# A change to a kernel

A Trainium2 kernel in raw Bass. Each change is traced through the code before it is run; then its result is given, and at the end why.

## The inputs

From the reference program:

~~~python
kernel_name = 'mk_decoder_postln_d4_seqx_r8_480f0d'
~~~

The reference program's inputs, by name, type and shape:

~~~text
x: float32 [8, 256, 256]
ctx_2048: float32 [8, 64, 256]
mask_BxS2_bk0: bool [8, 64]
L0_attn_W_qkv: float32 [768, 256]
L0_attn_b_qkv: float32 [768]
L0_attn_W_out: float32 [256, 256]
L0_attn_b_out: float32 [256]
L0_xattn_Wq: float32 [256, 256]
L0_xattn_bq: float32 [256]
L0_xattn_Wkv: float32 [256, 512]
L0_xattn_bkv: float32 [512]
L0_xattn_Wp: float32 [256, 256]
L0_xattn_bp: float32 [256]
L0_ffn_w1: float32 [704, 256]
L0_ffn_w2: float32 [704, 256]
L0_ffn_w3: float32 [256, 704]
L1_attn_w_qkv: float32 [5120, 256]
L1_attn_w_o: float32 [256, 2048]
L1_attn_q_norm_w: float32 [128]
L1_attn_q_norm_b: float32 [128]
L1_attn_k_norm_w: float32 [128]
L1_attn_k_norm_b: float32 [128]
L1_xattn_wq: float32 [256, 256]
L1_xattn_bq: float32 [256]
L1_xattn_wkv: float32 [512, 256]
L1_xattn_bkv: float32 [512]
L1_xattn_wp: float32 [256, 256]
L1_xattn_bp: float32 [256]
L1_ffn_w1: float32 [1024, 256]
L1_ffn_g1: float32 [256]
L1_ffn_w2: float32 [1024, 256]
L1_ffn_g2: float32 [256]
L1_ffn_w3: float32 [256, 1024]
L1_ffn_g3: float32 [1024]
L2_attn_Wq: float32 [256, 256]
L2_attn_Wk: float32 [256, 256]
L2_attn_Wv: float32 [256, 256]
L2_attn_Wo: float32 [256, 256]
L2_attn_rms_w: float32 [256]
L2_xattn_Wq: float32 [256, 256]
L2_xattn_Wg: float32 [256, 256]
L2_xattn_bg: float32 [256]
L2_xattn_Wkv: float32 [512, 256]
L2_xattn_Wo: float32 [256, 256]
L2_ffn_gate_w: float32 [1024, 256]
L2_ffn_gate_b: float32 [1024]
L2_ffn_val_w: float32 [1024, 256]
L2_ffn_val_b: float32 [1024]
L2_ffn_out_w: float32 [256, 1024]
L2_ffn_out_b: float32 [256]
L3_attn_Wq: float32 [256, 4096]
L3_attn_Wk: float32 [256, 512]
L3_attn_Wv: float32 [256, 512]
L3_attn_Wo: float32 [4096, 256]
L3_attn_q_norm_w: float32 [128]
L3_attn_k_norm_w: float32 [128]
L3_ffn_w_gate: float32 [1024, 256]
L3_ffn_w_up: float32 [1024, 256]
L3_ffn_w_down: float32 [256, 1024]
~~~

## The kernel

This version passes the check below. Parts that the changes do not touch are left out, as marked.

~~~python
from contextlib import ExitStack
import numpy as np
import concourse.bass as bass
from concourse import mybir
P = 128
SEQS = 8
TOK = 256
TT = TOK // P
DM = 256
KC = DM // P
CTX = 64
HEADS = 16
DH = DM // HEADS
PAD = 32
PCH = HEADS * PAD // P
WIDE = 128
F704, F1024 = 704, 1024
NEG = -1e30
MAGIC = 12582912.0
HALF_MAGIC = 1024.0
LN_EPS = 1e-5
F32 = mybir.dt.float32
BF16 = mybir.dt.bfloat16
F16 = mybir.dt.float16
U8 = mybir.dt.uint8
U32 = mybir.dt.uint32
ALU = mybir.AluOpType
# ... lines 28 to 34 stand in the diff
    ("L1A", [("wq", (KC, 2048)), ("wg", (KC, 2048)), ("wk", (KC, 512)), ("wv", (KC, 512)), ("wo", (16, DM)),
             ("gb", (4, WIDE)), ("gbs", (4, WIDE)), ("cs", (TT, 2, WIDE))]),
    ("L1X", [("wq", (KC, DM)), ("wp", (KC, DM)), ("wk", (KC, DM)), ("wv", (KC, DM)),
             ("bq", (KC,)), ("bk", (KC,)), ("bv", (DM,)), ("bp", (DM,)), ("hm", (HEADS // KC,)), ("um", (2,))]),
    ("L1F", [("w1", (KC, F1024)), ("w2", (KC, F1024)), ("w3", (8, DM)), ("g1", (DM,)), ("g2", (DM,)), ("g3", (F1024,))]),
    ("L2A", [("wqk", (KC, 512)), ("wv", (KC, DM)), ("wo", (PCH, DM)), ("rms", (PCH,)), ("cs", (TT, 2, DM)),
             ("qd", (HEADS,)), ("kd", (HEADS,)), ("dm", (HEADS, P)), ("hb", (P,))]),
    ("L2X", [("wq", (KC, DM)), ("wg", (KC, DM)), ("wk", (KC, DM)), ("wv", (KC, DM)), ("wo", (KC, DM)), ("bg", (DM,)),
             ("bd", (136,))]),
    ("L2F", [("w1", (KC, F1024)), ("w2", (KC, F1024)), ("w3", (8, DM)), ("b1", (F1024,)), ("b2", (F1024,)), ("b3", (DM,))]),
    ("L3A", [("wq", (KC, 4096)), ("wk", (KC, 512)), ("wv", (KC, 512)), ("wo", (32, DM)), ("gb", (4, WIDE)),
             ("gbs", (4, WIDE)), ("cs", (TT, 2, WIDE))]),
    ("L3X", [("cr", (SEQS, DM))]),
# ... lines 48 to 53 left out
    return sum(columns(s) for _, s in entries)
class Views(dict):
    def __init__(self, tile, entries):
        at = 0
# ... lines 58 to 66 left out
class Counted:
    def __init__(self, eng, own):
        self.eng, self.own, self.count = eng, own, {}
    def __call__(self, ins, sem=None, free=False):
        sem = self.own if sem is None else sem
        ins.then_inc(sem, 1)
        self.count[id(sem)] = self.count.get(id(sem), 0) + 1
        if not free:
            self.eng.wait_ge(sem, self.count[id(sem)])
class Core:
    def __init__(self, nc, ctx):
# ... lines 78 to 81 left out
        self.X = self.sb("X", [P, (SEQS + 2) * TT, DM])
        self.const = self.sb("const", [P, width(CONSTS)])
        self.k = Views(self.const, CONSTS)
        self.idb = self.sb("idb", [P, P], BF16)
        self.idh = self.sb("idh", [P, P], F16)
        self.causal = self.sb("causal_bf", [P, P], BF16)
# ... lines 88 to 92 left out
        self.Xc = self.sb("Xc", [P, TT, DM])
        self.XT = self.sb("XT", [P, KC, TOK])
        self.R = self.sb("R", [P, TT, DM])
        self.On = self.sb("On", [P, TT, DM])
        self.oT = self.sb("oT", [P, KC, TOK])
# ... lines 98 to 101 left out
        self.ps = ctx.enter_context(nc.psum_tensor("ps", [P, 8, 512], F32))
        self.loaded = [ctx.enter_context(nc.semaphore(f"loaded_{name}")) for name, _ in BLOBS]
    def sb(self, name, shape, dt=F32):
        return self.ctx.enter_context(self.nc.sbuf_tensor("s_" + name, shape, dt))
    def bank(self, n, dt=F32):
        b = self.ps[:, n, :]
        return b if dt is F32 else b.bitcast(dt)
class Sublayer:
    def __init__(self, core, n):
        self.core, self.nc = core, core.nc
# ... lines 112 to 115 left out
        self.loaded = core.loaded[n]
        (self.x_copied, self.xT_made, self.xT_ready, self.y_made, self.var_ready, self.rstd_ready,
         self.vec_step, self.on_ready, self.oT_made, self.oT_ready, self.y_read) = self.sem(
# ... lines 119 to 124 left out
    def sb(self, name, shape, dt=F32):
        return self.ctx.enter_context(self.nc.sbuf_tensor(f"{self.tag}_{name}", shape, dt))
    def sem(self, *names):
        new = [self.ctx.enter_context(self.nc.semaphore(f"{self.tag}_{name}")) for name in names]
        self.sems += new
        return new
    def clear(self):
        with self.nc.Block() as block:
            @block.gpsimd
            def _(pool):
                for s in self.sems:
                    pool.sem_clear(s)
# ... lines 137 to 139 left out
    def pe_turn_x(self, pe, bank=0, t=0):
        c = self.core
        pe.wait_ge(self.x_copied, t + 1)
# ... lines 143 to 147 left out
    def act_xT(self, a, bank=0, t=0):
        c = self.core
        a.wait_ge(self.xT_made, t + 1)
        a.copy(c.XT[:], c.bank(bank).rearrange("p (k t) -> p k t", k=KC)).then_inc(self.xT_ready, 1)
# ... lines 152 to 162 left out
    def pe_project_on(self, pe, w, bank=1, t=0, tiles=range(TT)):
# ... lines 164 to 168 left out
        if j == TT - 1:
            last.then_inc(self.y_made, 1)
    def act_oT(self, a, turn_bank=2, t=0):
        c = self.core
        a.wait_ge(self.oT_made, t + 1)
        a.copy(c.oT[:], c.bank(turn_bank).rearrange("p (k t) -> p k t", k=KC)).then_inc(self.oT_ready, 1)
    def vec_norm(self, v, i, bank, bias=None, apart=False):
        c = self.core
        e = v.eng
        e.wait_ge(self.y_made, 1)
# ... lines 179 to 181 left out
    def vec_norm_rest(self, v, i, bias=None):
# ... lines 183 to 187 left out
    def vec_norm_of(self, v, at):
        self.vec_norm_stats(v)
        self.vec_norm_scale(v, at)
    def vec_norm_stats(self, v):
# ... lines 192 to 198 left out
    def vec_norm_scale(self, v, at, t=0):
# ... lines 200 to 205 left out
    def vec_add_y(self, v, at, bank, bias, t=0):
        c = self.core
        v.eng.wait_ge(self.y_made, t + 1)
        v(v.eng.tensor_tensor(c.R[:], c.X[:, bass.ds(at * TT, TT), :], c.bank(bank).rearrange("p (j d) -> p j d", j=TT),
                              ALU.add), self.y_read)
        v(v.eng.tensor_tensor(c.R[:], c.R[:], over(bias, TT), ALU.add))
# ... lines 212 to 214 left out
            def _(pe):
                self.pe_turn_on(pe)
                self.pe_project_on(pe, w)
            @block.scalar
            def _(a):
                self.act_oT(a)
            @block.vector
            def _(eng):
                v = Counted(eng, self.vec_step)
                self.vec_add_y(v, SEQS, 1, bias)
                self.vec_norm_of(v, SEQS)
            @block.gpsimd
            def _(g):
                self.pool_rstd(g)
# ... lines 229 to 232 left out
            def _(eng):
                self.vec_norm_of(Counted(eng, self.vec_step), SEQS)
            @block.gpsimd
            def _(g):
                self.pool_rstd(g)
        self.clear()
    def pool_rstd(self, g, t=0):
        c = self.core
        g.wait_ge(self.var_ready, t + 1)
        g.tensor_tensor(c.rs[:], c.ve[:], c.mhalf[:, 0:TT], ALU.pow).then_inc(self.rstd_ready, 1)
def over(ap, n):
    return ap.rearrange("p (o d) -> p o d", o=1).broadcast_to([ap.shape[0], n, ap.shape[1]])
def spread(ap, n):
    return ap.rearrange("p (h o) -> p h o", o=1).broadcast_to([ap.shape[0], ap.shape[1], n])
def project(pe, out, lhs, rhs, n=KC):
    for k in range(n):
        last = pe.matmul(out, lhs(k), rhs(k), start=(k == 0), stop=(k == n - 1))
    return last
def causal_scores(pe, c, bank, q, k, K=slice(0, P)):
    for j in range(TT):
        lo = j * P
        out = bank[:, lo:lo + (j + 1) * P]
        pe.matmul(out, q[:, lo:lo + P], k[:, 0:(j + 1) * P], start=True, stop=False)
        last = pe.matmul(out[:, j * P:(j + 1) * P], c.idb[:], c.causal[:], start=False, stop=True)
    return last
def turn_probs(pe, out, p, ident):
    pe.transpose(out[:, 0:P], p[:, 0:P], ident)
    pe.transpose(out[:, P:2 * P], p[:, P:2 * P], ident)
# ... lines 261 to 462 stand in the diff
def quantize_heads(v, x, am, sc, inv, tmp):
    e = v.eng
    v(e.tensor_reduce(am, heads_of(x), AX.X, ALU.max, apply_absolute_value=True))
    v(e.tensor_scalar(sc, am, 1.0 / 127.0, 1e-8, ALU.mult, ALU.max))
    v(e.reciprocal(inv, sc))
    v(e.tensor_tensor(heads_of(tmp), heads_of(x), spread(inv, DH), ALU.mult))
    v(e.tensor_scalar(tmp, tmp, MAGIC, MAGIC, ALU.add, ALU.subtract))
def sublayer_l0_cross(core, n, prefetch):
    nc, c = core.nc, core
    KEYS = SEQS * CTX
    KT = KEYS // P
    ROWS = 4 * DH
    QCH = HEADS * ROWS // P
    with Sublayer(core, n) as S:
# ... lines 477 to 482 left out
        kT = S.sb("kT", [P, QCH, KEYS], BF16)
        qT = S.sb("qT", [P, 2, QCH, TOK], BF16)
        vT = S.sb("vT", [P, KC, KEYS])
        V = S.sb("V", [P, KT, DM], BF16)
# ... lines 487 to 493 left out
        nmx, nms = (S.sb(x, [P, 2, TT, HEADS]) for x in ("negmax", "negmax_scaled"))
        sm = S.sb("sums", [P, 2, TT, HEADS])
        ri = S.sb("rsums", [P, TT, HEADS])
        (mm_made, row_ready, turned, q_made, q_ready, qT_made, qT_ready, scores_made, max_ready, exp_ready, steps_ready,
         probs_turned, probs_ready, o_made, o_read, prep_act) = S.sem(
# ... lines 499 to 509 left out
        def pe_q(pe, j, t=0):
            pe.wait_ge(S.xT_ready, t + 1)
# ... lines 512 to 525 left out
        def act_take_q(a, b, j, t=0):
            a.wait_ge(qT_made, TT * t + j + 1)
            a.copy(qT[:, b, :, j * P:(j + 1) * P], rows_of(j)).then_inc(qT_ready, 1)
        with nc.Block() as block:
            @block.sync
            def _(sp):
                prefetch(sp)
            @block.gpsimd
            def _(g):
                g.memset(rq[:], 0.0).then_inc(prep_act, 1)
                g.memset(less[:], -HALF_MAGIC)
            @block.tensor
            def _(pe):
                pe.wait_ge(S.loaded, 16)
# ... lines 540 to 545 left out
                for t in range(KT):
# ... lines 547 to 549 left out
                    turn_rows(pe, 6 + t % 2, t % 2).then_inc(turned, 1)
                pe.wait_ge(row_ready, KT + 2)
                for t in range(KT):
                    for f in range(KC):
                        last = pe.transpose(c.bank(t)[:, f * P:(f + 1) * P], vT[:, f, t * P:(t + 1) * P], c.k["ident"])
                    last.then_inc(turned, 1)
                for f in range(KC):
                    pe.wait_ge(row_ready, KT + 3 + f)
                    pe.matmul(c.bank(4)[:, f * P:(f + 1) * P], vsb[:], c.k["ident"], start=True, stop=True).then_inc(turned, 1)
# ... lines 559 to 564 left out
            def _(a):
                for t in range(KT):
                    a.wait_ge(turned, t + 1)
                    a.copy(kT[:, :, t * P:(t + 1) * P], rows_of(6 + t % 2)).then_inc(qT_ready, 1)
# ... lines 569 to 572 left out
            def _(eng):
                v = Counted(eng, S.vec_step)
                eng.wait_ge(S.loaded, 16)
                eng.wait_ge(prep_act, 1)
                for t in range(KT):
# ... lines 578 to 582 left out
                    if t >= 2:
                        eng.wait_ge(turned, t - 1)
# ... lines 585 to 593 left out
                    v(eng.tensor_scalar(vT[:, f, :], c.bank(4 + f), w["bv"][:, f:f + 1], None, ALU.add))
# ... lines 595 to 617 left out
        U = TT * HEADS
        units = [(b, j, h) for b in range(SEQS) for j in range(TT) for h in range(HEADS)]
        SCORES = (4, 5, 2)
        with nc.Block() as block:
            @block.tensor
            def _(pe):
                def scores(u):
# ... lines 625 to 632 left out
                def turn(u):
# ... lines 634 to 640 left out
                def values(u):
# ... lines 642 to 673 left out
            def _(a):
                def take(u):
# ... lines 676 to 678 left out
                    a.activation(pT[:, u % 3, :], c.bank(6 + u % 2, F16)[:, 0:KEYS], ACT.Identity,
                                 bias=less[:, 0:1]).then_inc(probs_ready, 1)
                for u in range(SEQS * U + 3):
                    if u < SEQS * U:
# ... lines 683 to 686 left out
                        a.activation(pf[:, u % 3, :], c.bank(SCORES[u % 3]), ACT.Exp, scale=qs[:, b % 2, j, h:h + 1],
                                     bias=nms[:, b % 2, j, h:h + 1], accum_out=sm[:, b % 2, j, h:h + 1]).then_inc(exp_ready, 1)
# ... lines 689 to 700 left out
            def _(eng):
                v = Counted(eng, S.vec_step)
                def steps(u):
# ... lines 704 to 747 left out
            def _(g):
                for b in range(SEQS):
                    S.pool_rstd(g, b)
# ... lines 751 to 792 left out
def sublayer_l0_ffn(core, n, prefetch):
    nc, c = core.nc, core
    FCH = 6
    rows = [P] * 5 + [F704 - 5 * P]
    NS = SEQS
# ... lines 798 to 808 left out
            def _(sp):
                prefetch(sp)
            @block.tensor
            def _(pe):
                mean_pe(pe)
            @block.scalar
            def _(a):
                mean_act(a)
                ternary_act(a)
            @block.vector
            def _(eng):
                v = Counted(eng, S.vec_step)
                mean_vec(v)
                v(eng.tensor_scalar(mean[:, 0:3], mean[:, 0:3], 1e-8, None, ALU.add))
                ternary_vec(v)
# ... lines 824 to 908 left out
            def _(g):
                for t in range(NS):
                    S.pool_rstd(g, t)
# ... lines 912 to 956 left out
            def _(sp):
                prefetch(sp)
            @block.tensor
            def _(pe):
                mean_pe(pe)
# ... lines 962 to 989 left out
        def whole(v, out, scratch, sem, free=False):
# ... lines 991 to 1238 left out
def sublayer_l1_cross(core, n, prefetch):
    nc, c = core.nc, core
    HC = HEADS // KC
    PAIRS = HEADS // 2
    VW = 2 * DH + 2
    U = TT * KC
    NS = SEQS
# ... lines 1246 to 1251 left out
        kT = S.sb("kT", [P, KC, SEQS + 1, CTX])
# ... lines 1253 to 1255 left out
        qT = S.sb("qT", [P, 2, KC, TOK])
        pr = S.sb("pr", [P, 2, HC * CTX])
# ... lines 1258 to 1261 left out
        ri = S.sb("ri", [P, PAIRS, 2])
# ... lines 1263 to 1298 left out
        rows = [w["wq"][:, t:t + 1, :] for t in range(KC)] + [w["wp"][:, t:t + 1, :] for t in range(KC)]
        with nc.Block() as block:
            @block.sync
            def _(sp):
                prefetch(sp)
# ... lines 1304 to 1321 left out
                    v(eng.tensor_tensor(t_, c.bank(2 + s_ // 2)[:, (s_ % 2) * DM:(s_ % 2 + 1) * DM], w["bv"], ALU.add))
# ... lines 1323 to 1353 left out
            def _(a):
                for t in range(len(rows)):
                    a.wait_ge(w_turned, t + 1)
                    out = (wqT if t < KC else wpT)[:, :, (t % KC) * P:(t % KC + 1) * P]
                    a.copy(out, c.bank(6 + t % 2)[:, 0:KC * P].rearrange("p (k t) -> p k t", k=KC)).then_inc(w_taken, 1)
                S.act_xT(a)
            @block.gpsimd
            def _(g):
                for u in range(2):
                    g.tensor_copy(ctx2[:, :, :, u, :], c.k["cT"]).then_inc(ctx_ready, 1)
# ... lines 1364 to 1366 left out
            def _(g):
                pool_keys_values(g, 0, 0)
# ... lines 1369 to 1485 left out
def sublayer_grouped_attn(core, n, prefetch, kind):
    nc, c = core.nc, core
    gated = kind == "L1A"
    H = 16 if gated else 32
    KV, REP = 4, H // 4
    NG = H // 4
    HALF = WIDE // 2
    U = SEQS * H
# ... lines 1494 to 1505 left out
    number = {x: r for r, x in enumerate(turned_tasks)}
    before = {(i, g): tasks[k - 1][1:] if k else None for k, (_, i, g) in enumerate(tasks)}
# ... lines 1508 to 1546 left out
        qT = S.sb("qT", [P, 2, 4, TOK])
        kT = S.sb("kT", [P, 2, KV, TOK])
        V = S.sb("V", [P, 2, TT, KV * WIDE])
# ... lines 1550 to 1552 left out
        OT = S.sb("OT", [P, 4, TOK])
        pr = S.sb("probs", [P, 4, 3 * P])
        prT = S.sb("probsT", [P, 2, 3 * P])
        nmx, sm, ri = (S.sb(x, [P, H, TT]) for x in ("negmax", "sums", "rsums"))
# ... lines 1557 to 1691 left out
            def _(sp):
                prefetch(sp)
# ... lines 1694 to 1706 left out
                def turn(u):
                    pe.wait_ge(probs_ready, u + 1)
                    if u:
                        pe.wait_ge(probsT_ready, u)
                    turn_probs(pe, c.bank(6), pr[:, u % 4, :], c.k["ident"]).then_inc(probs_turned, 1)
# ... lines 1712 to 1764 left out
                def take_out(u):
                    a.wait_ge(o_made, u + 1)
                    if u >= 4:
                        a.wait_ge(part_made, u - 3)
                    a.copy(OT[:, u % 4, :], c.bank(7)[:, 0:TOK]).then_inc(o_used, 1)
# ... lines 1770 to 1832 left out
                v(eng.tensor_copy(hidden[:, P:2 * P], c.k["causal"]))
# ... lines 1834 to 1872 left out
            def _(p):
                for s in STEPS:
                    for i, g, j in stats_after.get(s - (not gated), []):
                        pool_pow(p, i, g, j)
                    if s >= H and (s - 5) % H == 0 and s - 5 <= U:
                        S.pool_rstd(p, (s - 5) // H - 1)
        S.clear()
def sublayer_l2_attn(core, n, prefetch):
    nc, c = core.nc, core
    HALF = DH // 2
    U = HEADS // 2
    NS = SEQS
    with Sublayer(core, n) as S:
# ... lines 1886 to 1890 left out
        qT = S.sb("qT", [P, 2, 2, PCH, TOK])
        qd = S.sb("qd", [P, PCH, P])
        V = S.sb("V", [P, 2, TT, HEADS * PAD])
        kv = S.sb("kv", [P, PCH, P])
        sd = S.sb("sd", [P, 3, 2, TT, P])
        OT = S.sb("OT", [P, PCH, TOK])
# ... lines 1897 to 1902 left out
        def pe_qk(pe, j, t=0):
            pe.wait_ge(S.xT_ready, t + 1)
            project(pe, c.bank(1 + j), lambda k: c.XT[:, k, j * P:(j + 1) * P], lambda k: w["wqk"][:, k, :]).then_inc(qk_made, 1)
# ... lines 1906 to 1915 left out
        def pe_v(pe, t=0):
            pe.wait_ge(rp_ready, 4 * t + 2)
            for j in range(TT):
                last = project(pe, c.bank(1)[:, j * DM:(j + 1) * DM], lambda k: c.XT[:, k, j * P:(j + 1) * P],
                               lambda k: w["wv"][:, k, :])
            last.then_inc(v_made, 1)
# ... lines 1922 to 1958 left out
        def pe_y(pe, j):
# ... lines 1960 to 1972 left out
        def vec_sum(v, at, t=0):
# ... lines 1974 to 1979 left out
            def _(sp):
                prefetch(sp)
# ... lines 1982 to 1990 left out
                    v(eng.tensor_scalar(w["wo"][:, k, :], w["wo"][:, k, :], w["rms"][:, k:k + 1], None, ALU.mult))
# ... lines 1992 to 1995 left out
            def _(g):
                g.memset(V[:], 0.0).then_inc(v_ready, 1)
                pool_decay(g)
# ... lines 1999 to 2010 left out
            def _(a):
                S.act_xT(a)
                a.wait_ge(v_ready, 1)
                act_v(a, 0)
                for x in range(5):
                    act_piece(a, 0, x)
        S.clear()
        with nc.Block() as block:
            @block.tensor
            def _(pe):
# ... lines 2021 to 2023 left out
                def scores(u):
# ... lines 2025 to 2029 left out
                    at, chunks = heads(u)
# ... lines 2031 to 2036 left out
                def values(u):
                    b = u // U
                    at, chunks = heads(u)
# ... lines 2040 to 2082 left out
            def _(a):
                def take_outputs(m):
# ... lines 2085 to 2133 left out
            def _(g):
                for b in range(NS):
                    pool_rs(g, b)
                    pool_decay(g, b)
                    S.pool_rstd(g, b)
# ... lines 2139 to 2141 left out
            def _(pe):
                for j in range(TT):
                    pe_y(pe, j)
            @block.vector
            def _(eng):
                v = Counted(eng, S.vec_step)
                vec_variance(v)
                vec_sum(v, SEQS)
                S.vec_norm_of(v, SEQS)
            @block.gpsimd
            def _(g):
                pool_rs(g)
                S.pool_rstd(g)
        S.clear()
def sublayer_l2_cross(core, n, prefetch):
    nc, c = core.nc, core
    HC = HEADS // KC
    CW = P + HC
    NS = SEQS
    with Sublayer(core, n) as S:
# ... lines 2162 to 2165 left out
        KV = S.sb("KV", [P, 2, KC, CW])
# ... lines 2167 to 2174 left out
        with nc.Block() as block:
            @block.sync
            def _(sp):
                prefetch(sp)
            @block.tensor
            def _(pe):
# ... lines 2181 to 2186 left out
                for s_ in range(SEQS):
                    at = slice(CTX * (s_ % 2), CTX * (s_ % 2) + CTX)
# ... lines 2189 to 2195 left out
            def _(a):
                for m in range(SEQS // 2):
                    a.wait_ge(k_min, m + 1)
                    a.activation(ke[:, m], km[:, m], ACT.Exp).then_inc(k_exp, 1)
# ... lines 2200 to 2327 left out
def sublayer_l3_cross(core, n, prefetch):
    nc, c = core.nc, core
    NS = SEQS
    with Sublayer(core, n) as S:
# ... lines 2332 to 2338 left out
        pr = S.sb("pr", [P, TT, CTX])
        pT = S.sb("pT", [CTX, TT, P])
        nmx, sm, ri = (S.sb(x, [P, 2, TT]) for x in ("negmax", "sums", "rsums"))
        ci_ready, scores_made, max_ready, exp_ready, turned, turned_ready = S.sem(
# ... lines 2343 to 2345 left out
            def _(sp):
                prefetch(sp)
                sp.wait_ge(S.loaded, 16)
            @block.vector
            def _(eng):
                v = Counted(eng, S.vec_step)
                v(eng.tensor_copy(mk[:], c.mask[:].bitcast(U8)))
                v(eng.tensor_scalar(mn[:], mk[:], -NEG, NEG, ALU.mult, ALU.add))
                v(eng.tensor_reduce(valid[:], heads_of(mk[:], SEQS), AX.X, ALU.max))
                v(eng.tensor_scalar(mk[:], mk[:], float(DM) ** -0.5, None, ALU.mult))
        S.clear()
        with nc.Block() as block:
            @block.tensor
            def _(pe):
                for s in range(NS + 2):
# ... lines 2361 to 2379 left out
                    if t >= 0:
                        pe.wait_ge(turned_ready, t + 1)
                        if t:
                            pe.wait_ge(S.y_read, TT * t)
# ... lines 2384 to 2386 left out
                        last.then_inc(S.y_made, 1)
            @block.scalar
            def _(a):
                for s in range(NS + 2):
                    t = s - 2
                    if t >= 0:
                        a.wait_ge(turned, t + 1)
                        if t:
                            a.wait_ge(S.y_made, t)
                        a.copy(pT[:].rearrange("p j t -> p (j t)"), c.bank(2)[0:CTX, 0:TOK]).then_inc(turned_ready, 1)
# ... lines 2397 to 2399 left out
                    if 0 <= t < NS:
                        a.wait_ge(max_ready, t + 1)
                        for j in range(TT):
                            a.activation(pr[:, j, :], sc[:, j, :], ACT.Exp, bias=nmx[:, t % 2, j:j + 1],
                                         accum_out=sm[:, t % 2, j:j + 1]).then_inc(exp_ready, 1)
            @block.vector
            def _(eng):
                v = Counted(eng, S.vec_step)
                for s in range(NS + 3):
# ... lines 2409 to 2411 left out
                    if 0 <= t < NS:
                        masks = [heads_of(m_[:], SEQS)[:, t, :] for m_ in (mk, mn)]
                        eng.wait_ge(scores_made, t + 1)
                        if t:
                            eng.wait_ge(exp_ready, TT * t)
# ... lines 2417 to 2421 left out
                    if 0 <= t < NS:
                        eng.wait_ge(exp_ready, TT * (t + 1))
                        v(eng.reciprocal(ri[:, t % 2, :], sm[:, t % 2, :]))
                        v(eng.tensor_scalar(ri[:, t % 2, :], ri[:, t % 2, :], valid[:, bass.ds(t, 1)], None, ALU.mult))
                        eng.wait_ge(S.y_made, t + 1)
# ... lines 2427 to 2432 left out
            def _(g):
                for s in range(NS + 2):
                    if s < NS:
                        if s:
                            g.wait_ge(S.xT_made, s)
                        g.tensor_copy(c.Xc[:], c.X[:, bass.ds((s + 1) * TT, TT), :]).then_inc(S.x_copied, 1)
                        if s >= 2:
                            g.wait_ge(S.y_made, s - 1)
# ... lines 2441 to 2454 left out
def build(nc, x, mask, const, blobs, out):
    ctx = ExitStack()
    with ctx:
        core = Core(nc, ctx)
# ... lines 2459 to 2461 left out
        def load(sp, n):
            if n < len(BLOBS):
                entries = BLOBS[n][1]
                sp.dma_start(core.region[n % 2][:, 0:width(entries)], blobs[n]).then_inc(core.loaded[n], 16)
        with nc.Block() as block:
            @block.sync
            def _(sp):
                sp.dma_start(core.X[:, TT:(SEQS + 1) * TT, :], x.rearrange("b (t p) d -> p (b t) d", p=P)).then_inc(x_loaded, 16)
                sp.dma_start(core.const[:], const).then_inc(x_loaded, 16)
                sp.dma_start(core.mask[:], mask).then_inc(x_loaded, 16)
                load(sp, START)
                sp.wait_ge(x_loaded, 48)
# ... lines 2474 to 2481 left out
            def _(v):
                v.wait_ge(x_loaded, 48)
                v.tensor_copy(core.idb[:], core.k["ident"])
                v.tensor_copy(core.idh[:], core.k["ident"])
                v.tensor_copy(core.causal[:], core.k["causal"])
# ... lines 2487 to 2491 left out
            def _(sp):
                sp.dma_start(out.rearrange("b (t p) d -> p (b t) d", p=P), core.X[:, TT:(SEQS + 1) * TT, :]).then_inc(stored, 16)
                sp.wait_ge(stored, 16)
def _kxn(w):
    return w.reshape(w.shape[0] // P, P, w.shape[1]).transpose(1, 0, 2)
def _rows(b):
    return np.broadcast_to(b.reshape(1, -1), (P, b.size))
def _cols(b):
    return b.reshape(-1, P).T
def _pad_heads(w):
    z = np.zeros(w.shape[:-1] + (HEADS, PAD), w.dtype)
    z[..., :DH] = w.reshape(w.shape[:-1] + (HEADS, DH))
    return z.reshape(w.shape[:-1] + (HEADS * PAD,))
def _layout(a):
# ... lines 2506 to 2514 stand in the diff
    w3 = np.zeros((6 * P, DM), np.float32)
    w3[:F704] = a["L0_ffn_w3"].T
    out["L0F"] = dict(w1=_kxn(a["L0_ffn_w1"].T), w2=_kxn(a["L0_ffn_w2"].T), w3=_kxn(w3))
    halves = np.concatenate([np.arange(0, WIDE, 2), np.arange(1, WIDE, 2)])
    swap = np.concatenate([np.arange(WIDE // 2, WIDE), np.arange(WIDE // 2)])
    inv = (np.float32(1.0) / np.float32(1e6) ** (np.arange(0, WIDE, 2, dtype=np.float32) / np.float32(WIDE))).astype(np.float32)
    ang = np.arange(TOK, dtype=np.float32)[:, None] * inv[None, :]
    cos, sin = np.cos(ang), np.sin(ang)
    cs = np.stack([np.concatenate([cos, cos], 1), np.concatenate([-sin, sin], 1)], 1)
    cs = cs.reshape(TT, P, 2, WIDE).transpose(1, 0, 2, 3).astype(np.float32)
    def turn_halves(m, heads):
        return m.reshape(m.shape[0], heads, WIDE)[:, :, halves].reshape(m.shape[0], heads * WIDE)
    W = a["L1_attn_w_qkv"].T
# ... lines 2528 to 2542 left out
    out["L2A"] = dict(wqk=_kxn(np.concatenate([a["L2_attn_Wq"], a["L2_attn_Wk"]], 1)), wv=_kxn(a["L2_attn_Wv"]),
                      wo=_kxn(pad_rows(a["L2_attn_Wo"])), rms=_cols(_pad_heads(a["L2_attn_rms_w"])),
# ... lines 2545 to 2552 left out
    rows = np.zeros((P, SEQS, DM), np.float32)
    rows[:CTX] = a["ctx_2048"].transpose(1, 0, 2)
    out["L3X"] = dict(cr=rows)
    out["L1X"] = dict(wq=_kxn(a["L1_xattn_wq"]), wp=_kxn(a["L1_xattn_wp"]),
                      wk=_kxn(a["L1_xattn_wkv"][:DM].T), wv=_kxn(a["L1_xattn_wkv"][DM:].T),
                      bq=_cols(a["L1_xattn_bq"]), bk=_cols(a["L1_xattn_bkv"][:DM]),
                      bv=_rows(a["L1_xattn_bkv"][DM:]), bp=_rows(a["L1_xattn_bp"]),
# ... lines 2560 to 2571 left out
def kernel(**inputs):
# ... lines 2573 to 2580 left out
    tables = dict(ident=np.eye(P, dtype=np.float32),
                  causal=np.where(idx[None, :] > idx[:, None], NEG, 0.0).astype(np.float32),
# ... lines 2583 to 2598 left out
~~~

## The check

Each version is built for the chip and then run in the instruction-level simulator with its race detector on. The run must end, and the outputs must be finite and agree with the reference within bounds. A version can fail by a data race, a semaphore race, a deadlock, NaN or inf, wrong values, a read of memory that it has not written, or a refusal by the build. The simulator fills memory that was never written with NaN and refuses most reads of bytes that still belong to an earlier tile.

## Change 1, to the kernel above

~~~diff
--- before.py
+++ after.py
@@ -28,7 +28,7 @@
 ACT = mybir.ActivationFunctionType
 AX = mybir.AxisListType
 BLOBS = [
-    ("L0A", [("w", (KC, 2 * HEADS * PAD + DM)), ("wo", (PCH, DM)), ("bqk", (2 * PCH,)), ("bv", (DM,)), ("bo", (DM,))]),
+    ("L0A", [("w", (KC, 3 * DM)), ("wo", (KC, DM)), ("bqk", (2 * KC,)), ("bv", (DM,)), ("bo", (DM,)), ("par", (2,))]),
     ("L0X", [("wq", (KC, DM)), ("wk", (KC, DM)), ("wv", (KC, DM)), ("wp", (KC, DM)), ("bq", (DM,)), ("bk", (DM,)),
              ("bv", (KC,)), ("bp", (DM,))]),
     ("L0F", [("w1", (KC, F704)), ("w2", (KC, F704)), ("w3", (6, DM))]),
@@ -261,202 +261,247 @@
     return pe.transpose(out[:, 2 * P:3 * P], p[:, 2 * P:3 * P], ident)
 def sublayer_l0_attn(core, n, prefetch):
     nc, c = core.nc, core
-    QK = 2 * PCH
+    PAIRS = HEADS // 2
+    U = SEQS * PAIRS
+    SLOTS = range(U + PAIRS)
+    STEP_AT = {0: ("X", 1), 1: ("Q", 1), 2: ("K", 1), 3: ("O0", -1), 4: ("O1", -1), 5: ("oT", -1), 6: ("Y", -1), 7: ("V", 1)}
+    steps = [("X", 0), ("Q", 0), ("K", 0), ("V", 0)]
+    step_at = {}
+    for s in SLOTS:
+        what, ahead = STEP_AT[s % PAIRS]
+        i = s // PAIRS + ahead
+        if 0 <= i < SEQS:
+            step_at[s] = (what, i)
+            steps.append((what, i))
+    number = {x: m for m, x in enumerate(steps)}
+    BY_ACT, BY_VEC = ("X", "Q", "K", "oT"), ("Q", "V", "O0", "O1", "Y")
+    def act_through(x):
+        return sum(y[0] in BY_ACT for y in steps[:number[x] + 1])
+    def vec_through(x):
+        return sum(y[0] in BY_VEC for y in steps[:number[x] + 1])
     with Sublayer(core, n) as S:
         w = S.w
-        qk = S.sb("qk", [P, 2, QK, TOK])
+        qb = S.sb("qb", [P, KC])
+        qT = S.sb("qT", [P, 2, 2, KC, TOK])
+        kT = S.sb("kT", [P, 2, KC, TOK])
         V = S.sb("V", [P, 2, TT, HEADS * PAD])
-        OT = S.sb("OT", [P, PCH, TOK])
-        pr = S.sb("probs", [P, 2, 3 * P])
-        prT = S.sb("probsT", [P, 2, 3 * P])
-        nmx = S.sb("negmax", [P, 2, HEADS, TT])
-        sm, ri = (S.sb(x, [P, 2, HEADS, TT]) for x in ("sums", "rsums"))
-        (qk_made, qk_ready, v_made, v_ready, scores_made, max_ready, exp_ready, probs_ready, turned,
-         turned_ready, o_made, o_ready) = S.sem("qk_made", "qk_ready", "v_made", "v_ready", "scores_made", "max_ready", "exp_ready",
-                         "probs_ready", "turned", "turned_ready", "o_made", "o_ready")
-        def pe_qk(pe, ch, t=0):
-            m = QK * t + ch
-            if ch == 0:
-                pe.wait_ge(S.xT_ready, t + 1)
-            if m >= 2:
-                pe.wait_ge(qk_ready, m - 1)
-            project(pe, c.bank(1 + ch % 2)[:, 0:TOK], lambda k: w["w"][:, k, ch * P:(ch + 1) * P],
-                    lambda k: c.XT[:, k, :]).then_inc(qk_made, 1)
-        def vec_qk(v, ch, b, t=0):
-            v.eng.wait_ge(qk_made, QK * t + ch + 1)
-            v(v.eng.tensor_scalar(qk[:, b, ch, :], c.bank(1 + ch % 2)[:, 0:TOK], w["bqk"][:, ch:ch + 1],
-                                  DH ** -0.5 if ch < PCH else 1.0, ALU.add, ALU.mult), qk_ready, free=True)
-        def pe_v(pe, j):
-            project(pe, c.bank(0)[:, j * DM:(j + 1) * DM], lambda k: c.XT[:, k, j * P:(j + 1) * P],
-                    lambda k: w["w"][:, k, 2 * HEADS * PAD:]).then_inc(v_made, 1)
-        def vec_v(v, b, t=0):
-            v.eng.wait_ge(v_made, TT * (t + 1))
-            for j in range(TT):
-                v(v.eng.tensor_tensor(heads_of(V[:, b, j, :])[:, :, 0:DH], heads_of(c.bank(0)[:, j * DM:(j + 1) * DM]),
-                                      heads_of(w["bv"]), ALU.add), v_ready, free=True)
-        def pe_y(pe, j, t=0):
-            last = project(pe, c.bank(1)[:, j * DM:(j + 1) * DM], lambda k: OT[:, k, j * P:(j + 1) * P],
-                           lambda k: w["wo"][:, k, :], PCH)
-            if j == TT - 1:
-                last.then_inc(S.y_made, 1)
+        OT = S.sb("OT", [P, 2, 4, TOK])
+        pr = S.sb("probs", [P, 4, 2, 3 * P])
+        prT = S.sb("probsT", [P, 2, 4, 3 * P])
+        nmx = S.sb("negmax", [P, 4, TT, 2])
+        ri = S.sb("rsums", [P, TT, HEADS])
+        Xb = c.Xc
+        (qb_ready, xb_ready, side_made, side_act, side_vec, scores_made, max_ready, exp_ready, turned, first_ready, second_ready,
+         o_made, o_ready) = S.sem("qb_ready", "xb_ready", "side_made", "side_act", "side_vec", "scores_made", "max_ready", "exp_ready",
+                                  "turned", "first_ready", "second_ready", "o_made", "o_ready")
+        side = c.bank(7)
+        halves = side.rearrange("p (j d) -> p j d", j=2)
+        def quad(p):
+            i, m = p // PAIRS, p % PAIRS // 2
+            return i, m, m // 2, m % 2
+        def pe_side(pe, x):
+            what, i = x
+            m = number[x]
+            if m:
+                pe.wait_ge(side_act, act_through(steps[m - 1]))
+                pe.wait_ge(side_vec, vec_through(steps[m - 1]))
+            if what == "X":
+                for k in range(KC):
+                    for j in range(TT):
+                        last = pe.transpose(halves[:, k, j * P:(j + 1) * P], c.X[:, (i + 1) * TT + j, k * P:(k + 1) * P], c.k["ident"])
+            elif what in ("Q", "K"):
+                at = 0 if what == "Q" else KC
+                for ch in range(KC):
+                    last = project(pe, halves[:, ch, :], lambda k: w["w"][:, k, (at + ch) * P:(at + ch + 1) * P],
+                                   lambda k: c.XT[:, k, :])
+            elif what == "V":
+                for j in range(TT):
+                    last = project(pe, halves[:, j, :], lambda k: c.XT[:, k, j * P:(j + 1) * P],
+                                   lambda k: w["w"][:, k, 2 * DM:])
+            elif what in ("O0", "O1"):
+                j = int(what[1])
+                if j == 0:
+                    pe.wait_ge(o_ready, 4 * i + 4)
+                for m in range(4):
+                    last = pe.transpose(side[:, m * P:(m + 1) * P], OT[:, i % 2, m, j * P:(j + 1) * P], c.k["ident"])
+            elif what == "oT":
+                for k in range(KC):
+                    for j in range(TT):
+                        last = pe.transpose(halves[:, k, j * P:(j + 1) * P], c.On[:, j, k * P:(k + 1) * P], c.k["ident"])
+            else:
+                for j in range(TT):
+                    last = project(pe, halves[:, j, :], lambda k: c.oT[:, k, j * P:(j + 1) * P], lambda k: w["wo"][:, k, :])
+            last.then_inc(side_made, 1)
+        def act_side(a, x):
+            what, i = x
+            if what not in BY_ACT:
+                return
+            a.wait_ge(side_made, number[x] + 1)
+            if what == "X":
+                last = a.copy(c.XT[:], halves)
+            elif what == "Q":
+                for ch in range(KC):
+                    last = a.activation(qT[:, i % 2, 0, ch, :], halves[:, ch, :], ACT.Identity, scale=w["par"][:, 0:1],
+                                        bias=qb[:, ch:ch + 1])
+            elif what == "K":
+                for ch in range(KC):
+                    last = a.activation(kT[:, i % 2, ch, :], halves[:, ch, :], ACT.Identity, bias=w["bqk"][:, KC + ch:KC + ch + 1])
+            else:
+                last = a.copy(c.oT[:], halves)
+            last.then_inc(side_act, 1)
+        def vec_side(v, x):
+            what, i = x
+            if what not in BY_VEC:
+                return
+            e = v.eng
+            e.wait_ge(side_made, number[x] + 1)
+            if what == "Q":
+                for ch in range(KC):
+                    v(e.tensor_scalar(qT[:, i % 2, 1, ch, :], halves[:, ch, :], w["bqk"][:, ch:ch + 1], w["par"][:, 1:2],
+                                      ALU.add, ALU.mult), side_vec if ch == KC - 1 else None, free=True)
+            elif what == "V":
+                for j in range(TT):
+                    v(e.tensor_tensor(heads_of(V[:, i % 2, j, :])[:, :, 0:DH], heads_of(halves[:, j, :]), heads_of(w["bv"]), ALU.add),
+                      side_vec if j == TT - 1 else None, free=True)
+            elif what in ("O0", "O1"):
+                j = int(what[1])
+                rows = heads_of(side)
+                v(e.reciprocal(ri[:, j, :], rows[:, :, DH]))
+                v(e.tensor_tensor(heads_of(c.On[:, j, :]), rows[:, :, 0:DH], spread(ri[:, j, :], DH), ALU.mult), side_vec, free=True)
+            else:
+                e.wait_ge(xb_ready, i + 1)
+                v(e.tensor_tensor(c.R[:], Xb[:], halves, ALU.add), side_vec)
+                S.vec_norm_stats(v)
         with nc.Block() as block:
             @block.sync
             def _(sp):
                 prefetch(sp)
             @block.tensor
             def _(pe):
+                def scores(p):
+                    i, m, ch, e = quad(p)
+                    if p % PAIRS == 0:
+                        pe.wait_ge(side_act, act_through(("K", i)))
+                        pe.wait_ge(side_vec, vec_through(("Q", i)))
+                    if p >= 2:
+                        pe.wait_ge(exp_ready, p - 1)
+                    for j in range(TT):
+                        for x in range(2):
+                            r = slice(PAD * (2 * (p % 2) + x), PAD * (2 * (p % 2) + x) + PAD)
+                            pe.matmul(c.bank(2 * (p % 2) + x)[:, j * P:(2 * j + 1) * P], qT[r, i % 2, e, ch, j * P:(j + 1) * P],
+                                      kT[r, i % 2, ch, 0:(j + 1) * P], start=(j == 0), stop=False)
+                    for x in range(2):
+                        for j in range(TT):
+                            last = pe.matmul(c.bank(2 * (p % 2) + x)[:, 2 * j * P:(2 * j + 1) * P], c.idb[:], c.causal[:], start=False,
+                                             stop=(j == TT - 1))
+                    last.then_inc(scores_made, 1)
+                def turn(p):
+                    pe.wait_ge(exp_ready, p + 1)
+                    if p:
+                        pe.wait_ge(first_ready, p)
+                        pe.wait_ge(second_ready, p)
+                    for x in range(2):
+                        last = turn_probs(pe, c.bank(4 + x), pr[:, p % 4, x, :], c.k["ident"])
+                    last.then_inc(turned, 1)
+                def values(q):
+                    i, m = q // 4, q % 4
+                    pe.wait_ge(first_ready, 2 * q + 2)
+                    pe.wait_ge(second_ready, 2 * q + 2)
+                    if m == 0:
+                        pe.wait_ge(side_vec, vec_through(("V", i)))
+                    if q:
+                        pe.wait_ge(o_ready, q)
+                    for j in range(TT):
+                        for r in range(4):
+                            h = 8 * (m // 2) + 2 * r + m % 2
+                            last = pe.matmul(c.bank(6)[r * PAD:(r + 1) * PAD, j * P:TOK], V[:, i % 2, j, h * PAD:(h + 1) * PAD],
+                                             prT[:, q % 2, r, 2 * j * P:(j + 2) * P], start=(j == 0), stop=(j == TT - 1))
+                    last.then_inc(o_made, 1)
                 pe.wait_ge(S.loaded, 16)
-                S.pe_turn_x(pe)
-                for ch in range(QK):
-                    pe_qk(pe, ch)
-                for j in range(TT):
-                    pe_v(pe, j)
+                pe.wait_ge(qb_ready, 1)
+                for x in steps[:4]:
+                    pe_side(pe, x)
+                for s in SLOTS:
+                    if s < U:
+                        scores(s)
+                    if 0 <= s - 2 < U:
+                        turn(s - 2)
+                    if s in step_at:
+                        pe_side(pe, step_at[s])
+                    if s % 2 == 0 and 0 <= s - 4 < U:
+                        values((s - 4) // 2)
             @block.scalar
             def _(a):
-                S.act_xT(a)
+                def exps(p):
+                    a.wait_ge(max_ready, p + 1)
+                    if p >= 4:
+                        a.wait_ge(turned, p - 3)
+                    for x in range(2):
+                        for j in range(TT):
+                            cols = slice(0, P) if j == 0 else slice(P, 3 * P)
+                            last = a.activation(pr[:, p % 4, x, cols], c.bank(2 * (p % 2) + x)[:, cols], ACT.Exp,
+                                                bias=nmx[:, p % 4, j, x:x + 1])
+                    last.then_inc(exp_ready, 1)
+                def take_first(p):
+                    a.wait_ge(turned, p + 1)
+                    if p >= 4:
+                        a.wait_ge(o_made, p // 2 - 1)
+                    a.copy(prT[:, p // 2 % 2, 2 * (p % 2), :], c.bank(4)[:, 0:3 * P]).then_inc(first_ready, 1)
+                def take_out(q):
+                    a.wait_ge(o_made, q + 1)
+                    a.copy(OT[:, q // 4 % 2, q % 4, :], c.bank(6)[:, 0:TOK]).then_inc(o_ready, 1)
+                a.wait_ge(qb_ready, 1)
+                for x in steps[:4]:
+                    act_side(a, x)
+                for s in SLOTS:
+                    if s < U:
+                        exps(s)
+                    if 0 <= s - 2 < U:
+                        take_first(s - 2)
+                    if s in step_at:
+                        act_side(a, step_at[s])
+                    if s % 2 == 0 and 0 <= s - 4 < U:
+                        take_out((s - 4) // 2)
             @block.vector
             def _(eng):
                 v = Counted(eng, S.vec_step)
-                v(eng.tensor_copy(c.Xc[:], c.X[:, TT:2 * TT, :]), S.x_copied)
+                def maxima(p):
+                    eng.wait_ge(scores_made, p + 1)
+                    s = c.ps[:, 2 * (p % 2):2 * (p % 2) + 2, :]
+                    v(eng.tensor_reduce(nmx[:, p % 4, 0, :], s[:, :, 0:P], AX.X, ALU.max, negate=True), free=True)
+                    v(eng.tensor_reduce(nmx[:, p % 4, 1, :], s[:, :, P:3 * P], AX.X, ALU.max, negate=True), max_ready, free=True)
+                def take_second(p):
+                    eng.wait_ge(turned, p + 1)
+                    if p >= 4:
+                        eng.wait_ge(o_made, p // 2 - 1)
+                    v(eng.tensor_copy(prT[:, p // 2 % 2, 2 * (p % 2) + 1, :], c.bank(5)[:, 0:3 * P]), second_ready, free=True)
+                eng.wait_ge(S.loaded, 16)
                 v(eng.memset(V[:], 0.0))
-                v(eng.memset(OT[:], 0.0))
-                eng.wait_ge(S.loaded, 16)
-                for ch in range(QK):
-                    vec_qk(v, ch, 0)
-                vec_v(v, 0)
-        S.clear()
-        U = HEADS
-        NS = SEQS
-        with nc.Block() as block:
-            @block.tensor
-            def _(pe):
-                def scores(u):
-                    b, h = u // U, u % U
-                    if b and h == 0:
-                        pe.wait_ge(qk_ready, QK * b)
-                    if u >= 2:
-                        pe.wait_ge(exp_ready, u - 1)
-                    r = slice(PAD * (h % 4), PAD * (h % 4) + PAD)
-                    causal_scores(pe, c, c.bank(4 + u % 2), qk[r, b % 2, h // 4, :], qk[r, b % 2, PCH + h // 4, :]).then_inc(
-                        scores_made, 1)
-                def turn(u):
-                    pe.wait_ge(probs_ready, u + 1)
-                    if u:
-                        pe.wait_ge(turned_ready, u)
-                    turn_probs(pe, c.bank(6), pr[:, u % 2, :], c.k["ident"]).then_inc(turned, 1)
-                def values(u):
-                    b, h = u // U, u % U
-                    pe.wait_ge(turned_ready, u + 1)
-                    if b and h == 0:
-                        pe.wait_ge(v_ready, TT * b)
-                    if h % 4 == 0 and u >= 8:
-                        pe.wait_ge(o_ready, u // 4 - 1)
-                    at, d = slice(PAD * (h % 4), PAD * (h % 4) + PAD), slice(h * PAD, (h + 1) * PAD)
-                    o, t = c.bank(3 + 4 * (h // 4 % 2)), prT[:, u % 2, :]
-                    pe.matmul(o[at, 0:TOK], V[:, b % 2, 0, d], t[:, 0:TOK], start=True, stop=False)
-                    pe.matmul(o[at, P:TOK], V[:, b % 2, 1, d], t[:, TOK:TOK + P], start=False, stop=True).then_inc(o_made, 1)
-                scores(0)
-                for u in range(NS * U + 3):
-                    b, r = u // U, u % U
-                    if u + 1 < NS * U:
-                        scores(u + 1)
-                    if 2 <= u < NS * U + 2:
-                        turn(u - 2)
-                    if u >= 3:
-                        values(u - 3)
-                    if b == NS:
-                        continue
-                    if r == 1:
-                        S.pe_turn_x(pe, t=b)
-                    if r in (3, 4):
-                        if b:
-                            pe.wait_ge(o_ready, PCH * b)
-                        pe_y(pe, r - 3)
-                    if 6 <= r < 6 + QK:
-                        if r == 6:
-                            pe.wait_ge(S.y_read, b + 1)
-                        pe_qk(pe, r - 6, b)
-                    if r >= 6 + QK:
-                        pe_v(pe, r - 6 - QK)
-            @block.scalar
-            def _(a):
-                def take_turned(u):
-                    a.wait_ge(turned, u + 1)
-                    if u >= 2:
-                        a.wait_ge(o_made, u - 1)
-                    a.copy(prT[:, u % 2, :], c.bank(6)[:, 0:3 * P]).then_inc(turned_ready, 1)
-                for u in range(NS * U + 2):
-                    b, r = u // U, u % U
-                    if u < NS * U:
-                        a.wait_ge(max_ready, u + 1)
-                        if u >= 2:
-                            a.wait_ge(turned, u - 1)
-                        s, p = c.bank(4 + u % 2), pr[:, u % 2, :]
-                        a.activation(p[:, 0:P], s[:, 0:P], ACT.Exp, bias=nmx[:, b % 2, r, 0:1], accum_out=sm[:, b % 2, r, 0:1])
-                        a.activation(p[:, P:3 * P], s[:, P:3 * P], ACT.Exp, bias=nmx[:, b % 2, r, 1:2],
-                                     accum_out=sm[:, b % 2, r, 1:2]).then_inc(exp_ready, 1)
-                    if u >= 2:
-                        take_turned(u - 2)
-                    if b < NS and r == 2:
-                        S.act_xT(a, t=b)
-            @block.vector
-            def _(eng):
-                v = Counted(eng, S.vec_step)
-                def normalize(u):
-                    b, h = u // U, u % U
-                    eng.wait_ge(exp_ready, u + 1)
-                    v(eng.reciprocal(ri[:, b % 2, h, :], sm[:, b % 2, h, :]))
-                    p = pr[:, u % 2, :]
-                    v(eng.tensor_scalar(p[:, 0:P], p[:, 0:P], ri[:, b % 2, h, 0:1], None, ALU.mult), free=True)
-                    v(eng.tensor_scalar(p[:, P:3 * P], p[:, P:3 * P], ri[:, b % 2, h, 1:2], None, ALU.mult), probs_ready,
-                      free=True)
-                def take_outputs(m):
-                    eng.wait_ge(o_made, 4 * m + 4)
-                    if m % PCH == 0:
-                        eng.wait_ge(S.y_made, m // PCH + 1)
-                    v(eng.tensor_copy(OT[:, m % PCH, :], c.bank(3 + 4 * (m % 2))[:, 0:TOK]), o_ready, free=True)
-                for u in range(NS * U + 3):
-                    b, r = u // U, u % U
-                    if u < NS * U:
-                        eng.wait_ge(scores_made, u + 1)
-                        s = c.bank(4 + u % 2)
-                        v(eng.tensor_reduce(nmx[:, b % 2, r, 0:1], s[:, 0:P], AX.X, ALU.max, negate=True), free=True)
-                        v(eng.tensor_reduce(nmx[:, b % 2, r, 1:2], s[:, P:3 * P], AX.X, ALU.max, negate=True), max_ready, free=True)
-                    if 1 <= u <= NS * U:
-                        normalize(u - 1)
-                    if u >= 6 and u % 4 == 2:
-                        take_outputs((u - 6) // 4)
-                    if b and r == 0:
-                        vec_v(v, b % 2, b - 1)
-                    if b == NS:
-                        continue
-                    if r == 0:
-                        v(eng.tensor_copy(c.Xc[:], c.X[:, bass.ds((b + 2) * TT, TT), :]), S.x_copied)
-                    if r == 5:
-                        S.vec_add_y(v, b, 1, w["bo"], b)
-                        S.vec_norm_stats(v)
-                    if r == 9:
-                        S.vec_norm_scale(v, b, b)
-                    if 7 <= r < 7 + QK:
-                        vec_qk(v, r - 7, (b + 1) % 2, b)
+                for b in range(2):
+                    for j in range(TT):
+                        v(eng.memset(heads_of(V[:, b, j, :])[:, :, DH:DH + 1], 1.0), free=True)
+                v(eng.tensor_scalar(qb[:], w["bqk"][:, 0:KC], w["par"][:, 0:1], None, ALU.mult), qb_ready)
+                for x in steps[:4]:
+                    vec_side(v, x)
+                for s in SLOTS:
+                    if s < U:
+                        maxima(s)
+                    if 0 <= s - 2 < U:
+                        take_second(s - 2)
+                    if s in step_at:
+                        vec_side(v, step_at[s])
+                    i = s // PAIRS - 1
+                    if s % PAIRS == 7 and i >= 0:
+                        S.vec_norm_scale(v, i + 1, i)
             @block.gpsimd
             def _(g):
-                for b in range(NS):
-                    S.pool_rstd(g, b)
-        S.clear()
-        with nc.Block() as block:
-            @block.tensor
-            def _(pe):
-                for j in range(TT):
-                    pe_y(pe, j)
-            @block.vector
-            def _(eng):
-                v = Counted(eng, S.vec_step)
-                S.vec_add_y(v, SEQS, 1, w["bo"])
-                S.vec_norm_of(v, SEQS)
-            @block.gpsimd
-            def _(g):
-                S.pool_rstd(g)
+                g.wait_ge(S.loaded, 16)
+                for i in range(SEQS):
+                    if i:
+                        g.wait_ge(side_vec, vec_through(("Y", i - 1)))
+                        S.pool_rstd(g, i - 1)
+                    g.tensor_tensor(Xb[:], c.X[:, (i + 1) * TT:(i + 2) * TT, :], over(w["bo"], TT), ALU.add).then_inc(xb_ready, 1)
+                S.pool_rstd(g, SEQS - 1)
         S.clear()
 def heads_of(ap, n=HEADS):
     return ap.rearrange("p (h d) -> p h d", h=n)
@@ -2506,9 +2551,10 @@
     out = {}
     pad_rows = lambda m: _pad_heads(m.T).T
     W, b = a["L0_attn_W_qkv"].T, a["L0_attn_b_qkv"]
-    out["L0A"] = dict(w=_kxn(np.concatenate([_pad_heads(W[:, 0:256]), _pad_heads(W[:, 256:512]), W[:, 512:]], 1)),
-                      wo=_kxn(pad_rows(a["L0_attn_W_out"].T)), bv=_rows(b[512:]), bo=_rows(a["L0_attn_b_out"]),
-                      bqk=_cols(np.concatenate([_pad_heads(b[0:256]), _pad_heads(b[256:512])])))
+    by_quad = a["L0_attn_W_out"].T.reshape(2, 4, 2, DH, DM).transpose(0, 2, 1, 3, 4).reshape(DM, DM)
+    odd = np.arange(P) // DH % 2
+    out["L0A"] = dict(w=_kxn(W), wo=_kxn(by_quad), bv=_rows(b[512:]), bo=_rows(a["L0_attn_b_out"]), bqk=_cols(b[:512]),
+                      par=((odd[:, None] == np.arange(2)[None, :]) * DH ** -0.5).astype(np.float32))
     out["L0X"] = dict(wq=_kxn(a["L0_xattn_Wq"]), wk=_kxn(a["L0_xattn_Wkv"][:, :DM]), wv=_kxn(a["L0_xattn_Wkv"][:, DM:]),
                       wp=_kxn(a["L0_xattn_Wp"]), bq=_rows(a["L0_xattn_bq"]), bk=_rows(a["L0_xattn_bkv"][:DM]),
                       bv=_cols(a["L0_xattn_bkv"][DM:]), bp=_rows(a["L0_xattn_bp"]))
~~~

### Trace

1. Hunks in order.
- Hunk 1: the `L0A` blob takes `w` (KC, 768), `wo` (KC, 256), `bqk` (4,), and a new `par` (2,).
- Hunk 2: three blocks of `sublayer_l0_attn` become one. New tiles are `qb`, `qT`, `kT`, `OT` [P,2,4,TOK], `pr` [P,4,2,384], `prT` [P,2,4,384], `nmx`, `ri`; `Xb` aliases `c.Xc`. Scores use banks 0 to 3, turns banks 4 and 5, values bank 6, and every side step bank 7. New semaphores are `qb_ready`, `xb_ready`, `side_made`, `side_act`, `side_vec`, `first_ready`, `second_ready`.
- Hunk 3: `_layout` unpads `w` and `bqk`, reorders `wo` as `by_quad`, and builds `par`.

2. Schedule. `PAIRS` = 8, `U` = 64, slots 0 to 71. The steps list is X0, Q0, K0, V0, then X1, Q1, K1 (slots 0 to 2), V1 (slot 7; slots 3 to 6 give i = -1 and are skipped), then X2, Q2, K2, O0(0), O1(0), oT(0), Y(0), V2, and so on to Y(7) at slot 70.

3. Who reads bank 7 after a Q step? `BY_ACT` is `("X", "Q", "K", "oT")` and `BY_VEC` is `("Q", "V", "O0", "O1", "Y")`. Q is the only name in both. For Q0, `number` = 1:
- TensorE writes `halves[:, ch, :]` and raises `side_made` to 2.
- ScalarE: `a.wait_ge(side_made, number[x] + 1)`, then `a.activation(qT[:, i % 2, 0, ch, :], halves[:, ch, :], ...)` for ch 0 and 1.
- VectorE: `e.wait_ge(side_made, number[x] + 1)`, then `e.tensor_scalar(qT[:, i % 2, 1, ch, :], halves[:, ch, :], ...)` for ch 0 and 1.

`halves` is `c.bank(7)` rearranged, so both channels lie in one 2 KiB bank on all 128 partitions.

4. Does any wait part these two readers? ScalarE before Q0 waits on `qb_ready` 1 and `side_made` 1 and 2. VectorE raises `qb_ready`, skips X0, and waits on `side_made` 2. `vec_side` never waits on `side_act`, and `act_side` never waits on `side_vec`. The same increment releases both engines. The Trainium skill, page "PSUM — Partial Sum Buffer", states that any two engines on one bank and quadrant collide, a ScalarE read with a VectorE read included, whether the columns match or not. It also states that colliding readers mostly get wrong data. The accesses are unordered in Q0 and in all eight Q steps: a PSUM bank conflict.

5. Are other banks shared between ScalarE and VectorE without order? Score banks: `maxima(p)` reads banks 2(p%2) and 2(p%2)+1, its second reduce raises `max_ready`, and `exps(p)` waits `max_ready` ≥ p+1. `scores(p)` waits `exp_ready` ≥ p-1 before it rewrites the banks of pair p-2. After a turn, ScalarE reads bank 4 and VectorE bank 5, which are separate, and `turn(p)` waits `first_ready` and `second_ready` ≥ p. Bank 6: `values(q)` waits `o_ready` ≥ q, raised by `take_out(q-1)`. These banks are ordered by the quoted waits.

6. Two TensorE row tiles in one bank? In `scores`, rows `PAD*(2*(p%2)+x)` go to bank `2*(p%2)+x`, one row tile per bank. The identity matmuls with K = 128 follow in the same banks, as in `causal_scores`. In `values`, four column tiles write partitions 0, 32, 64, 96 of bank 6, different quadrants. Written bits: j = 0 starts the bank and writes columns 0:128. j = 1 with `start=False` finds columns 128:384 clear and overwrites them. The causal mask then adds at 0:128 and 256:384. In `values`, j = 1 adds onto columns 128:256, which j = 0 wrote. The accumulation holds.

7. Same-engine neighbours on VectorE. `v(eng.memset(V[:], 0.0))` waits on itself. The ones memsets are `free=True` but increment `vec_step`, and the later reciprocal waits the whole count. TensorE reads the ones column in `values(0)` after `side_vec` ≥ 2, which V0's second add raises; those memsets have no wait of their own before that point, since the `qb` op waits only `qb_ready`. This rests on in-order completion on VectorE. The same holds for the first op of each free pair (`nmx[..., 0, :]`, `qT` ch 0, `V` j 0). The Trainium skill does not say how the race detector treats such order; this is a possible fault only, and it comes after Q0.

8. `nmx[:, p % 4]` is rewritten in `maxima(p)` after `scores_made` ≥ p+1. That follows `exp_ready` ≥ p-1, so `exps(p-4)` has read its slot. `pr[:, p % 4]` waits `turned` ≥ p-3. `prT` slot `p//2 % 2` at p = 4 waits `o_made` ≥ 1, which is `values(0)`. All three are closed.

9. Deadlock? At slot 4 TensorE issues scores(4), turn(2), values(0). values(0) needs first and second ≥ 2, from slots 2 and 3. `take_first(4)` at slot 6 needs `o_made` ≥ 1 from slot 4. O0(0) at slot 11 needs `o_ready` ≥ 4; values(3) and take_out(3) lie in slot 10. The last values(31) lies in slot 66, and O0(7) in slot 67 needs 32. Y(0) at slot 14 needs `xb_ready` ≥ 1, given at once. GpSimd then waits Y(0), runs `pool_rstd(g, 0)`, and writes `Xb` for sequence 1. `vec_norm_scale` at slot 15 follows. No cycle appears.

10. Double buffers. Q(i+1) at slot 8i+1 writes slot (i+1)%2 of `qT`; the scores of sequence i-1 ended at slot 8i-1, before that side step on TensorE. V(i+1) at slot 8i+7 overwrites the `V` of sequence i-1, last read by values at slot 8i+2. `c.XT` is rewritten by X(i+2) after V(i+1) on TensorE. `OT` slot i%2 is read at slots 8i+11 and 8i+12 and rewritten at slot 8i+20. `Xb` is rewritten after `side_vec` passes Y(i-1), the add that reads it. The lines of `vec_norm_stats` and `vec_norm_scale` are left out.

11. Values. For p, `quad` gives ch = m//2 and e = m%2. Row block r of chunk ch holds heads 8ch+2r and 8ch+2r+1, and `par[:, e]` zeroes the other head in q. The head is 8ch+2r+e, which matches `h` in `values`. ScalarE computes par·x + par·b through `qb`, equal to VectorE's (x+b)·par. After the O transposes, block 4m+r holds head (ch, r, e) in order (ch, e, r), which is `by_quad`'s transpose (0, 2, 1). Column `DH` carries the row sum from the ones column. The arithmetic agrees.

12. Space. `pr` and `prT` take 12 KiB each, `qT` 8, `kT` 4, `V` 8, `OT` 8: about 52 KiB against about 34 KiB before. The total cannot be formed from the printed lines, and the grouped-attention sublayer holds tiles of the same order.

13. Weighing. The unordered ScalarE and VectorE reads of bank 7 in step 4 arise on every schedule, at Q0, before any score. The in-order reliance of step 7 is only possible and comes later. The forecast is a data race by PSUM bank conflict; the remaining doubt is whether the detector counts two reads as a conflict.

Verdict before the run: it fails with a data race (chance of passing: 20 in 100).

### Result

The version failed with a data race.

~~~text
PsumBankConflict: PSUM bank conflict (core 0): Activation READ(ps) and the earlier DVE READ(ps) both use PSUM bank 7, partitions 0-31, and nothing orders them: the earlier instruction is DVE instruction #11 and engine Activation is only synchronized with DVE instructions through #9.
Prior Instruction I-2733 : DVE TensorScalarPtr out=[dt.float32@L0A_qT_set+768:[[2048, 128], [1, 256]]] in=[dt.float32@ps_set+3840:[[4096, 128], [1, 256]], dt.float32@s_weights_a_set+2049:[[8448, 128], [1, 1]], dt.float32@s_weights_a_set+2565:[[8448, 128], [1, 1]]] op0=AluOpType.add reverse0=False op1=AluOpType.mult reverse1=False apply_transpose=False is_tensor_scalar_addr=False is_scalar_tensor_tensor=False is_tensor_tensor_scan=False negate_second_output=False  update:S[L0A_side_vec]++1
Current Instruction I-2011 : ACT Activation wait:S[L0A_side_made]>=2 out=[dt.float32@L0A_qT_set:[[2048, 128], [1, 256]]] in=[dt.float32@ps_set+3584:[[4096, 128], [1, 256]], dt.float32@L0A_qb_set:[[2, 128], [1, 1]], dt.float32@s_weights_a_set+2564:[[8448, 128], [1, 1]], 0] func=ActivationFunctionType.Identity 
~~~

## Trying a fix

Step 4 found this fault. The message's DVE `TensorScalarPtr` is `vec_side` at Q0, channel 1 (`ps` offset 3840). Its `Activation` is `act_side` at Q0, channel 0 (offset 3584), released by `side_made` >= 2. A repair must order the two readers of bank 7.

~~~diff
--- before.py
+++ after.py
@@ -357,4 +357,5 @@
             e.wait_ge(side_made, number[x] + 1)
             if what == "Q":
+                e.wait_ge(side_act, act_through(x))
                 for ch in range(KC):
                     v(e.tensor_scalar(qT[:, i % 2, 1, ch, :], halves[:, ch, :], w["bqk"][:, ch:ch + 1], w["par"][:, 1:2],
~~~

`act_through(x)` counts ScalarE's own Q increment, so VectorE reads bank 7 only after both activations, in all eight Q steps. ScalarE needs only `maxima` and turns that VectorE issues earlier, so no cycle arises. The next `side_act` increment, at K, follows TensorE's wait on VectorE's Q, so the count cannot race. Left-out norm lines, the `free` operations and the space total could still hide a second fault, but a pass is likely. Chance of passing: 84 in 100.

The patched version passed the check.

The run confirms that `e.wait_ge(side_act, act_through(x))` clears the conflict without a deadlock; the patched version was not run on a chip. It cures the fault, giving up the overlap of the two Q reads. The mirror place is a wait on `side_vec` in `act_side` (not run). The try's "must order the two readers" is too strict: one engine could also take both Q reads. The forecast's "needs only `maxima` and turns that VectorE issues earlier" is false: TensorE issues the turns, and ScalarE also waits on `side_made` and `o_made`.

## Why change 1 failed

The rule comes from the Trainium skill, page "PSUM — Partial Sum Buffer": two engines on one bank and quadrant collide, read against read included, even at disjoint columns. By that page a chip would raise `PSUM_COLLISION` and mostly return wrong reads when the two overlap (not run). Before the change `vec_qk` alone read the Q results, on VectorE; in the score banks `max_ready` ordered ScalarE after VectorE.

The trace in hindsight. Steps 3 and 4 decided it, and they hold.

Step 13's doubt is settled: the detector counts two reads as a conflict. Step 7's possible fault, the `free=True` ops ordered only by VectorE's queue, stands in the printed Q branch of the patched version too, and was not reported; that settles nothing about the chip. Step 10 noted that `vec_norm_stats` and `vec_norm_scale` are left out. Step 12 compared space with a sublayer only partly printed; the build accepted the patched version.

To carry over. When a change splits the evacuation of one PSUM result between ScalarE and VectorE, check that the two engines read different banks or quadrants, or that a wait, or a chain of waits, puts one engine's read after the other's; a shared wait on the producer does not order them.
